# A change to a kernel

A Trainium2 kernel in raw Bass. Each change is traced through the code before it is run; then its result is given, and at the end why.

## The inputs

The reference program's inputs, by name, type and shape:

~~~text
x: float32 [4, 512, 512]
fside_BxS2xS2_0: float32 [4, 512, 512]
ctx_1024: float32 [4, 512, 256]
L0_attn_Wq: float32 [512, 512]
L0_attn_bq: float32 [512]
L0_attn_Wk: float32 [256, 512]
L0_attn_bk: float32 [256]
L0_attn_Wv: float32 [256, 512]
L0_attn_bv: float32 [256]
L0_attn_Wo: float32 [512, 512]
L0_attn_bo: float32 [512]
L0_attn_rand_matrix: float32 [16, 32]
L0_ffn_lut: float32 [16]
L0_ffn_gate_idx: int32 [1376, 512]
L0_ffn_up_idx: int32 [1376, 512]
L0_ffn_down_idx: int32 [512, 1376]
~~~

## The kernel

This version passes the check below. Parts that the changes do not touch are left out, as marked.

~~~python
from contextlib import ExitStack
import numpy as np
import concourse.bass as bass
from concourse import mybir
F32 = mybir.dt.float32
F16 = mybir.dt.float16
BF16 = mybir.dt.bfloat16
I32 = mybir.dt.int32
U16 = mybir.dt.uint16
ALU = mybir.AluOpType
ACT = mybir.ActivationFunctionType
AX = mybir.AxisListType
P = 128
B, S, D = 4, 512, 512
TILES = S // P
KD = D // P
H, HKV, DH = 16, 8, 32
E = DH // 2
HQK = H + HKV
NQK = HQK * DH
NQKV = NQK + HKV * DH
T8 = P // 16
# ... lines 23 to 26 left out
WIDTH = [min(P, HID - P * o) for o in range(OC)]
LUT = 16
WSCALE = 64.0
MAGIC = 1.5 * 2.0 ** 23
# ... lines 31 to 34 left out
TURN = float(np.float32(2 * np.pi * (1 - 4e-7)))
DEC = HID // 4
# ... lines 37 to 77 stand in the diff
        def pb(name, shape, dt):
            return ctx.enter_context(nc.psum_tensor(name, shape, dt))
        def sem(name):
            return ctx.enter_context(nc.semaphore(name))
        wqkv_h = sb("wqkv_h", [P, KD, NQKV], F16)
# ... lines 83 to 86 left out
        gate_l = sb("gate_l", [P, KD, HID], F16)
        up_h = sb("up_h", [P, KD, HID], F16)
        up_l = sb("up_l", [P, KD, HID], F16)
        down_h = sb("down_h", [P, OC, D], F16)
# ... lines 91 to 103 stand in the diff
        phalf = sb("phalf", [P, KD], F32)
        mhalf = sb("mhalf", [P, HQK], F32)
# ... lines 106 to 136 stand in the diff
        bw = sb("bw", [P, TILES * D], F32)
        mixed = sb("mixed", [P, 2, D], F32)
        wrow = sb("wrow", [P, D], F32)
        small = sb("small", [P, 64], F32)
        peak_x, peak_w = mixed[:, 0, :], mixed[:, 1, :]
# ... lines 142 to 160 left out
        sil = ffn_reg[:, OC * D:OC * D + 2 * S].rearrange("p (b s) -> p b s", b=2)
        dec_t = ffn_reg[:, 0:16 * DEC].rearrange("p (b j n) -> p b j n", b=2, j=8)
        dec_bits = ffn_reg[:, 16 * DEC:19 * DEC].bitcast(U16).rearrange("p (b j n) -> p b j n", b=2, j=3)
        dec_i = xbuf[:, 0:2 * DEC].bitcast(I32).rearrange("p (b n) -> p b n", b=2)
# ... lines 165 to 188 stand in the diff
        w_in, lut_ready = [sem("w_in_0"), sem("w_in_1")], sem("lut_ready")
        setup_p, setup_v, setup_a = sem("setup_p"), sem("setup_v"), sem("setup_a")
        cast_done, low_bit, bits_ready = sem("cast_done"), sem("low_bit"), sem("bits_ready")
        pool_pair = sem("pool_pair")
        idx_in = [sem("idx_in_0"), sem("idx_in_1")]
        pairs_done, picked, dec_hi, dec_lo = sem("pairs_done"), sem("picked"), sem("dec_hi"), sem("dec_lo")
        x_in = [sem(f"x_in_{m}") for m in range(TILES)]
        xnat_in, side_in, ctx_in = sem("xnat_in"), sem("side_in"), sem("ctx_in")
        x1_out, x1_back, x2_out = sem("x1_out"), sem("x1_back"), sem("x2_out")
        xres_in = [sem("xres_in_0"), sem("xres_in_1")]
# ... lines 199 to 214 stand in the diff
            sem("peak_ready"), sem("peakT_ready"), sem("ratio_ready"), sem("root_ready"),
            sem("smooth_ready"), sem("srow_ready"))
        steps_ready, quant_ready = sem("steps_ready"), sem("quant_ready")
        xqT_ready, wqT_ready, xqT_done, wqT_done = (
            sem("xqT_ready"), sem("wqT_ready"), sem("xqT_done"), sem("wqT_done"))
# ... lines 220 to 248 left out
                def slot(name, m=0):
                    beside(r, place(name, m), name)
# ... lines 251 to 262 left out
        def first(i):
            return isinstance(i, int) and i == 0
        def dec_target(k):
# ... lines 266 to 270 left out
            cols = slice(D // 2 * a, D // 2 * a + D // 2)
            return down_h[0:WIDTH[o], o, cols], down_l[0:WIDTH[o], o, cols], WIDTH[o], D // 2
        def ffn_bank(n, wide):
# ... lines 274 to 280 stand in the diff
                sp.dma_start(xa[:, m, :], xperm[0, P * m:P * m + P, :]).then_inc(x_in[m], 16)
            sp.dma_start(lut_sb[:], lut.rearrange("(a n) -> a n", a=1).broadcast_to([P, LUT])).then_inc(lut_in, 16)
# ... lines 283 to 296 left out
            for a in range(2):
                sp.dma_start(stage_w[a].rearrange("p (k n) -> p k n", k=2),
                             wqkv.rearrange("(a k p) n -> a p k n", a=2, p=P)[a]).then_inc(w_in[a], 16)
            sp.dma_start(stage_b[:, 0:NQKV], bqkv.rearrange("(a n) -> a n", a=1).broadcast_to([2, NQKV])).then_inc(const_in, 16)
            sp.dma_start(stage_b[:, NQKV:NQKV + D], bo.rearrange("(a n) -> a n", a=1).broadcast_to([2, D])).then_inc(const_in, 16)
            sp.dma_start(rowsel_sb, rowsel).then_inc(const_in, 16)
# ... lines 303 to 311 stand in the diff
                    load_idx(2)
            def decode(k, part):
                if part == 0:
# ... lines 315 to 326 stand in the diff
                        sp.wait_ge(norm_ready[1], TILES * (2 * i - 2) + m + 1)
                        sp.nop(nofuse=True)
                        sp.dma_start(xa[:, m, :], xperm[i, P * m:P * m + P, :]).then_inc(x_in[m], 16)
                slot("stats")
                sp.wait_ge(xT_ready, KD * (i + 1))
                sp.dma_start(xa[:], xnat[i].rearrange("(t p) d -> p t d", p=P)).then_inc(xnat_in, 16)
                slot("norm")
# ... lines 334 to 349 stand in the diff
                    sp.dma_start(x1_dram[i].rearrange("(t p) d -> t p d", p=P)[m], xa[:, m, :]).then_inc(x1_out, 16)
                slot("out")
# ... lines 352 to 358 stand in the diff
                elif step == "w_T" and r == 0:
                    sp.wait_ge(wqT_ready, 2 * i + 1)
                    sp.dma_start(ctx_sb, ctx_w[i].rearrange("(t p) d -> p t d", p=P)).then_inc(ctx_in, 16)
                elif step == "x_T" and r == 1:
# ... lines 363 to 387 left out
                        load_residual(j, m + 2)
            schedule(setup, attention, quant, decode, unit, sp)
# ... lines 390 to 396 stand in the diff
            pool.wait_ge(setup_p, 4)
            def cast(k):
# ... lines 399 to 405 left out
            def pair(k):
# ... lines 407 to 433 left out
            def attention(i, slot):
                def inverse_norms(m):
                    pool.wait_ge(n2_ready, TILES * i + m + 1)
                    nc.gpsimd.tensor_tensor(rn[:], rn[:], mhalf[:], ALU.pow).then_inc(rn_ready, 1)
                rsqrt_rows(0, i + 1)
                slot("stats")
                slot("norm")
# ... lines 441 to 456 stand in the diff
                if step == "norm2":
                    rsqrt_rows(1, 2 * i + 1)
# ... lines 459 to 471 left out
        def _(act):
            nc.scalar.preload_act_table(ACT.Silu)
            def setup(part):
# ... lines 475 to 478 left out
                elif part == 1:
                    act.wait_ge(setup_v, 1)
                    nc.scalar.activation(bias_h[:], stage_b, ACT.Copy).then_inc(setup_a, 1)
                    for a in range(2):
                        act.wait_ge(w_in[a], 16)
                        nc.scalar.activation(wqkv_h[:, 2 * a:2 * a + 2, :].rearrange("p k n -> p (k n)"), stage_w[a], ACT.Copy,
                                             scale=WSCALE).then_inc(setup_a, 1)
                else:
                    act.wait_ge(wo_in, 16)
                    nc.scalar.activation(wo_h[:].rearrange("p k n -> p (k n)"), stage_o, ACT.Copy,
                                         scale=WSCALE).then_inc(setup_a, 1)
            def pair(k, j):
                if k < CHUNKS:
# ... lines 492 to 497 left out
                    nc.scalar.activation(dec_t[0:rows, k % 2, j, 0:w], dec_low[k % 2][0:rows, 0:w], ACT.Identity,
                                         scale=lut_d[0:rows, j:j + 1],
                                         bias=lut_sb[0:rows, 2 * j:2 * j + 1]).then_inc(pairs_done, 1)
# ... lines 501 to 503 left out
            def normalize(a, n, src, dst):
                act.wait_ge(nmr_ready[a], n)
                for m in range(TILES):
                    nc.scalar.activation(dst[:, m, :], src[:, m, :], ACT.Identity, scale=rstd2[a][:, m:m + 1],
                                         bias=nmr2[a][:, m:m + 1]).then_inc(norm_ready[a], 1)
# ... lines 509 to 518 stand in the diff
                for k in range(KD):
                    act.wait_ge(xT_ready, KD * i + k + 1)
                    nc.scalar.activation(xnT[:, 0, k, :], fb[:, k, :], ACT.Copy).then_inc(xT_hi, 1)
                slot("norm")
                squares(0)
# ... lines 524 to 554 stand in the diff
                kd = (KD, KI)[r]
                if step == "norm2":
                    if not first(i):
# ... lines 558 to 581 left out
            def unit(j, u, wide):
                if u < OC:
# ... lines 584 to 587 left out
                    nc.scalar.activation(sil[0:M, u % 2, :], ffn_bank(2 * u, wide)[0:M], ACT.Silu,
                                         scale=1.0 / WSCALE).then_inc(silu_ready, 1)
# ... lines 590 to 595 left out
        def _(dve):
            V = nc.vector
            a_links, q_links = [0], [0]
            def setup(part):
                if part == 0:
                    dve.wait_ge(lut_in, 16)
                    V.tensor_scalar(lut_sb[:], lut_sb[:], WSCALE, None, ALU.mult).then_inc(lut_ready, 1)
                    dve.wait_ge(lut_ready, 1)
                    pairs = lut_sb[:].rearrange("p (j a) -> p a j", a=2)
                    V.tensor_tensor(lut_d[:], pairs[:, 1], pairs[:, 0], ALU.subtract).then_inc(lut_ready, 1)
                    bits(0)
# ... lines 607 to 623 stand in the diff
                        V.scalar_tensor_tensor(out=wqkv_l[:, half, :].rearrange("p k n -> p (k n)"), in0=stage_w[a], scalar=WSCALE,
                                               in1=wqkv_h[:, half, :].rearrange("p k n -> p (k n)"),
                                               op0=ALU.mult, op1=ALU.subtract).then_inc(setup_v, 1)
# ... lines 627 to 670 left out
            def norm_stats(a, i, n, src, link):
                stats, mv = stats2[a], mv2[a]
                if src is not None:
                    for m in range(TILES):
                        if a == 0:
                            dve.wait_ge(x_in[m], 16 * (i + 1))
                        last = V.bn_stats(stats[:, m, :], src[:, m, :])
                    link(i, last)
                else:
                    stats = x1_stats
                dve.nop(nofuse=True)
                for m in range(TILES):
                    last = V.bn_aggr(mv[:, m, :], stats[:, m, :])
# ... lines 684 to 686 left out
                V.scalar_tensor_tensor(out=nmr2[a][:], in0=mv[:, :, 0], scalar=-1.0, in1=rstd2[a][:],
                                       op0=ALU.mult, op1=ALU.mult).then_inc(nmr_ready[a], 1)
            def attention(i, slot):
# ... lines 690 to 705 stand in the diff
                norm_stats(0, i, i + 1, xa, link_a)
                slot("stats")
                for k in range(KD):
# ... lines 709 to 758 stand in the diff
                    if m < TILES:
                        dve.wait_ge(attn_ready, TILES * i + m + 1)
                        V.scalar_tensor_tensor(out=xa[:, m, :], in0=fb[:, m, :], scalar=1.0 / WSCALE, in1=xa[:, m, :],
                                               op0=ALU.mult, op1=ALU.add).then_inc(x1_ready, 1)
# ... lines 763 to 767 left out
            def quant(i, step, r):
                def link(ins):
                    link_q(i, ins)
# ... lines 771 to 839 left out
            def unit(j, u, wide):
# ... lines 841 to 845 left out
                if u > OC:
# ... lines 847 to 849 left out
                    V.scalar_tensor_tensor(out=xres[:, m % 2, :], in0=ffn_bank(m, wide), scalar=1.0 / WSCALE ** 2, in1=xres[:, m % 2, :],
                                           op0=ALU.mult, op1=ALU.add).then_inc(y_done, 1)
            schedule(setup, attention, quant, decode, unit, dve)
        @block.tensor
        def _(pe):
# ... lines 855 to 865 stand in the diff
                    for a, b in ((lh, rh), (lh, rl), (ll, rh)):
                        n += 1
                        last = T.matmul(dst, a, b, start=start and n == 1, stop=stop and n == total)
                return last
            def spread(dst, cols, blocks):
                for k in range(blocks):
                    last = T.matmul(dst[:, P * k:P * k + P], cols[:, k:k + 1].broadcast_to([P, P]), id32[:],
# ... lines 873 to 877 left out
            def attention(i, slot):
                def qkv(m):
                    n = TILES * i + m + 1
                    if m == 0:
# ... lines 882 to 887 stand in the diff
                        T.matmul(fb[:, b, :], ones2[:], bias_h[:, col], start=True, stop=False)
                        last = product(fb[:, b, :], [(xnT[:, 0, k, tok], xnT[:, 1, k, tok], wqkv_h[:, k, col],
                                                      wqkv_l[:, k, col]) for k in range(KD)], start=False)
                    last.then_inc(qkv_ready, 1)
# ... lines 892 to 895 left out
                for k in range(KD):
                    for m in range(TILES):
                        last = T.transpose(fb[:, k, P * m:P * m + P], xa[:, m, P * k:P * k + P], id32[:])
                    last.then_inc(xT_ready, 1)
                slot("norm")
                qkv(0)
# ... lines 902 to 954 stand in the diff
                    row = slice(P * m, P * m + P)
                    T.matmul(fb[:, m, :], ones2[:], bias_h[:, NQKV:NQKV + D], start=True, stop=False)
                    product(fb[:, m, :], [(oT_h[:, c, row], oT_l[:, c, row], wo_h[:, c, :], wo_l[:, c, :])
                                          for c in range(4)], start=False).then_inc(attn_ready, 1)
                slot("out")
            def quant(i, step, r):
                cols, kd = (D, INT)[r], (KD, KI)[r]
                if step == "peaks_T":
# ... lines 963 to 965 left out
                    for b, peak in enumerate((peak_x, peak_w)):
                        for k in range(kd):
                            last = T.transpose(qb[:, b, P * k:P * k + P], peak[:, P * k:P * k + P], id32[:])
# ... lines 969 to 1006 left out
            def unit(j, u, wide):
                if u < OC:
# ... lines 1009 to 1015 left out
                    for w, (wh, wl) in enumerate(((gate_h, gate_l), (up_h, up_l))):
                        last = product(ffn_bank(2 * u + w, wide)[0:WIDTH[u]],
# ... lines 1018 to 1029 left out
def kernel(**inputs):
    import concourse.bacc as bacc
    from concourse.bass_utils import run_bass_kernel_spmd
# ... lines 1033 to 1046 stand in the diff
        "side": host(inputs["fside_BxS2xS2_0"]),
        "ctx_w": host(inputs["ctx_1024"]),
        "wqkv": host(np.concatenate([np.asarray(inputs["L0_attn_Wq"]), np.asarray(inputs["L0_attn_Wk"]),
                                     np.asarray(inputs["L0_attn_Wv"])], axis=0).T),
        "bqkv": host(np.concatenate([np.asarray(inputs["L0_attn_bq"]), np.asarray(inputs["L0_attn_bk"]),
# ... lines 1052 to 1064 stand in the diff
    }
    nc = bacc.Bacc("TRN2", target_bir_lowering=False, num_devices=1)
    args = {k: nc.dram_tensor(k, a.shape, mybir.dt.from_np(a.dtype), kind="ExternalInput").ap()
            for k, a in arrays.items()}
    out = nc.dram_tensor("out", (B, S, D), F32, kind="ExternalOutput").ap()
    decoder_kernel(nc, out=out, **args)
    got = run_bass_kernel_spmd(nc, [arrays], core_ids=[0])
    return got.results[0]["out"]
~~~

## The check

Each version is built for the chip and then run in the instruction-level simulator with its race detector on. The run must end, and the outputs must be finite and agree with the reference within bounds. A version can fail by a data race, a semaphore race, a deadlock, NaN or inf, wrong values, a read of memory that it has not written, or a refusal by the build. The simulator fills memory that was never written with NaN and refuses most reads of bytes that still belong to an earlier tile.

## Change 1, to the kernel above

~~~diff
--- before.py
+++ after.py
@@ -37,41 +37,41 @@
 GU_CHUNKS = 2 * KD * HID // DEC
 CHUNKS = GU_CHUNKS + 2 * OC
 UNITS = OC + 1 + TILES
-A_LINKS = 22
+A_LINKS = 6
 Q_LINKS = 23
-PLACES = ("q_T", "q_split", "angles", "features", "features_half", "features_T", "scores", "scores_split", "mix")
+PLACES = ("rot", "n2", "proj", "angles", "scores", "mask", "mix")
 AFTER = 4 + len(PLACES) * TILES
 BEFORE = -1
 def place(name, m=0):
     return {"stats": 0, "norm": 1, "qkv": 2, "out": AFTER - 1}.get(name, 3 + len(PLACES) * m + (PLACES.index(name) if name in PLACES else 0))
 STEPS = [
-    ("norm2", 0, BEFORE), ("peak_x", 0, place("norm")), ("peak_w", 0, place("q_split", 0)),
-    ("peaks_T", 0, place("features_T", 0)), ("factors", 0, place("features_T", 0)),
+    ("norm2", 0, BEFORE), ("peak_x", 0, place("norm")), ("peak_w", 0, place("n2", 0)),
+    ("peaks_T", 0, place("angles", 0)), ("factors", 0, place("angles", 0)),
     ("spread", 0, place("scores", 0)), ("scale_x", 0, place("scores", 0)), ("scale_w", 0, place("mix", 0)),
-    ("round_x", 0, place("mix", 0)), ("ints_x", 0, place("q_split", 1)), ("round_w", 0, place("q_split", 1)),
-    ("ints_w", 0, place("angles", 1)), ("x_T", 0, place("features_half", 1)), ("w_T", 0, place("scores_split", 1)),
-    ("product_a", 0, place("mix", 1)), ("product_b", 0, place("q_split", 2)), ("peak_x", 1, place("q_split", 2)),
-    ("peak_w", 1, place("features_T", 2)), ("peaks_T", 1, place("scores_split", 2)),
-    ("factors", 1, place("scores_split", 2)), ("spread", 1, place("mix", 2)), ("scale_x", 1, place("mix", 2)),
-    ("scale_w", 1, place("q_split", 3)), ("round_x", 1, place("q_split", 3)), ("ints_x", 1, place("q_split", 3)),
-    ("round_w", 1, place("q_split", 3)), ("ints_w", 1, place("angles", 3)), ("x_T", 1, place("features", 3)),
-    ("w_T", 1, place("features_T", 3)), ("product_a", 1, place("scores", 3)), ("product_b", 1, place("mix", 3)),
+    ("round_x", 0, place("mix", 0)), ("ints_x", 0, place("n2", 1)), ("round_w", 0, place("n2", 1)),
+    ("ints_w", 0, place("proj", 1)), ("x_T", 0, place("angles", 1)), ("w_T", 0, place("mask", 1)),
+    ("product_a", 0, place("mix", 1)), ("product_b", 0, place("n2", 2)), ("peak_x", 1, place("n2", 2)),
+    ("peak_w", 1, place("angles", 2)), ("peaks_T", 1, place("mask", 2)),
+    ("factors", 1, place("mask", 2)), ("spread", 1, place("mix", 2)), ("scale_x", 1, place("mix", 2)),
+    ("scale_w", 1, place("n2", 3)), ("round_x", 1, place("n2", 3)), ("ints_x", 1, place("n2", 3)),
+    ("round_w", 1, place("n2", 3)), ("ints_w", 1, place("proj", 3)), ("x_T", 1, place("proj", 3)),
+    ("w_T", 1, place("angles", 3)), ("product_a", 1, place("scores", 3)), ("product_b", 1, place("mix", 3)),
     ("norm3", 0, place("mix", 3)), ("u_T_a", 0, place("out")), ("u_T_b", 0, AFTER)]
 UNIT_PLACE = [
-    BEFORE, place("stats"), place("qkv"), place("q_split", 0), place("features_T", 0), place("scores_split", 0),
-    place("q_split", 1), place("features_T", 1), place("scores_split", 1), place("q_split", 2),
-    place("scores_split", 2), place("mix", 2), place("angles", 3), place("scores_split", 3), place("mix", 3),
+    BEFORE, place("stats"), place("qkv"), place("n2", 0), place("angles", 0), place("mask", 0),
+    place("n2", 1), place("angles", 1), place("mask", 1), place("n2", 2),
+    place("mask", 2), place("mix", 2), place("proj", 3), place("mask", 3), place("mix", 3),
     place("out")]
 PARTS = 3
 SETUP_AT = (BEFORE, place("norm"), place("scores", 0))
 DECODE_AT = [
-    {"before": 0, "stats": 3, "norm": 3, "qkv": 3, "q_T": 1, "q_split": 2, "angles": 3, "features": 1,
-     "features_half": 1, "features_T": 1, "scores": 1, "scores_split": 3, "mix": 3, "out": 5, "after": 3},
-    {"before": 7, "stats": 3, "norm": 3, "qkv": 3, "q_T": 1, "q_split": 2, "angles": 1, "features": 1,
-     "features_half": 3, "features_T": 1, "scores": 1, "scores_split": 3, "mix": 2, "out": 6, "after": 0},
+    {"before": 0, "stats": 3, "norm": 3, "qkv": 3, "rot": 2, "n2": 3, "proj": 3, "angles": 2,
+     "scores": 1, "mask": 3, "mix": 2, "out": 5, "after": 3},
+    {"before": 7, "stats": 3, "norm": 3, "qkv": 3, "rot": 2, "n2": 2, "proj": 2, "angles": 3,
+     "scores": 1, "mask": 3, "mix": 2, "out": 6, "after": 0},
 ]
-def decoder_kernel(nc, xperm, xnat, side, ctx_w, wqkv, bqkv, wo, bo, rt, lut, gidx, uidx, didx,
-                   cosT, sinT, mask, ident, rowsel, out):
+def decoder_kernel(nc, xperm, xnat, side, ctx_w, wqkv, bqkv, wo, bo, rcos, rsin, lut, gidx, uidx, didx,
+                   cosT, sinT, mask, ident, rowsel, rsign, quarter, out):
     with ExitStack() as ctx:
         def sb(name, shape, dt):
             return ctx.enter_context(nc.sbuf_tensor(name, shape, dt))
@@ -91,13 +91,16 @@
         down_l = sb("down_l", [P, OC, D], F16)
         bias_h = sb("bias_h", [2, NQKV + D], F16)
         ones2 = sb("ones2", [2, P], F16)
-        rbd_h = sb("rbd_h", [P, 4 * E], F16)
-        rbd_l = sb("rbd_l", [P, 4 * E], F16)
+        rc_sb = sb("rc_sb", [P, P], F32)
+        rs_sb = sb("rs_sb", [P, P], F32)
+        rsign_sb = sb("rsign_sb", [P, 1], F32)
+        quarter_sb = sb("quarter_sb", [1, P], F32)
+        quarter_h = sb("quarter_h", [1, P], F16)
+        row1 = sb("row1", [1, 512], F16)
         cos_sb = sb("cos_sb", [P, TILES, DH], F32)
         sin_sb = sb("sin_sb", [P, TILES, DH], F32)
         mask_sb = sb("mask_sb", [P, 4], F32)
         id32 = sb("id32", [P, P], F32)
-        id16 = sb("id16", [P, P], F16)
         idb = sb("idb", [P, P], BF16)
         lut_sb = sb("lut_sb", [P, LUT], F32)
         lut_d = sb("lut_d", [P, LUT // 2], F32)
@@ -106,31 +109,26 @@
         xa = sb("xa", [P, TILES, D], F32)
         xnT = sb("xnT", [P, 2, KD, S], F16)
         rn = sb("rn", [P, HQK], F32)
-        region = sb("region", [P, 9216], F32)
+        region = sb("region", [P, 7936], F32)
         at = [0]
         def carve(words, dt=F32):
             a = region[:, at[0]:at[0] + words]
             at[0] += words
-            assert at[0] <= 9216, at
+            assert at[0] <= 7936, at
             return a if dt == F32 else a.bitcast(dt)
-        qc = carve(NQK).rearrange("p (h d) -> p h d", h=HQK)
-        qs = carve(NQK).rearrange("p (h d) -> p h d", h=HQK)
-        turns = carve(NQK).rearrange("p (h s e) -> p h s e", h=HQK, s=2)
-        sq = turns.rearrange("p h s e -> p h (s e)")
-        wrapped = carve(NQK).rearrange("p (h s e) -> p h s e", h=HQK, s=2)
-        feat = region[:, 0:2 * NQK].bitcast(F16).rearrange("p (h a f) -> p h a f", h=HQK, a=4)
-        feat_q, feat_k = feat[:, 0:H], feat[:, H:HQK]
-        qT_h = carve(NQK // 2, F16).rearrange("p (b t) -> p b t", b=HQK // 4)
-        qT_l = carve(NQK // 2, F16).rearrange("p (b t) -> p b t", b=HQK // 4)
-        fqT = carve(H * P // 2, F16).rearrange("p (h t) -> p h t", h=H)
-        fkT = carve(HKV * P // 2, F16)
+        def heads(a):
+            return a.rearrange("p (h d) -> p h d", h=HQK)
+        sq = carve(NQK).rearrange("p (h d) -> p h d", h=HQK)
+        qn = carve(NQK)
+        qT = carve(NQK)
+        qcos = carve(NQK)
+        qsin = carve(NQK)
+        whole = carve(NQK)
+        feat = qn
         am = carve(512)
-        am_h = carve(256, F16)
-        am_l = carve(256, F16)
         vtok = carve(256)
-        vrel = carve(256).rearrange("p (t d) -> p t d", t=T8)
-        v_h = carve(128, F16).rearrange("p (t d) -> p t d", t=T8)
-        v_l = carve(128, F16).rearrange("p (t d) -> p t d", t=T8)
+        vrel = carve(512).rearrange("p (b t d) -> p b t d", b=2, t=T8)
+        assert at[0] == 5888
         oT_h = carve(1024, F16).rearrange("p (c r) -> p c r", c=4)
         oT_l = carve(1024, F16).rearrange("p (c r) -> p c r", c=4)
         bx = sb("bx", [P, TILES * D], F32)
@@ -165,24 +163,20 @@
         dec_low = [xbuf[:, 2 * DEC:5 * DEC // 2].bitcast(U16), ffn_reg[:, 19 * DEC:20 * DEC - DEC // 2].bitcast(U16)]
         dec_cast = xbuf[:, 5 * DEC // 2:3 * DEC].bitcast(U16)
         stage_w = (bx[:], bw[:])
-        stage_o = region[:, 7168:7168 + KD * D]
+        stage_o = region[:, 5888:5888 + KD * D]
         stage_b = region[0:2, 0:NQKV + D]
         rowsel_sb = region[0:2, NQKV + D:NQKV + D + 1]
-        stage_r = wrow[:, 0:4 * E]
         fb = pb("fb", [P, 4, 512], F32)
         qb = pb("qb", [P, 2, 512], F32)
         cb = pb("cb", [P, 2, 512], F32)
         fbf = fb[:].rearrange("p b n -> p (b n)")
         qk_psum = fbf[:, 0:NQK].rearrange("p (h d) -> p h d", h=HQK)
         v_psum = fbf[:, NQK:NQKV]
-        qT_psum = fbf[:, 1024:1024 + NQK].rearrange("p (b t) -> p b t", b=HQK // 4)
-        proj_psum = fb[:, 2, 0:HQK * E].rearrange("p (h e) -> p h e", h=HQK)
-        fqT_psum = fb[:, 2, :].bitcast(F16).rearrange("p (h t) -> p h t", h=H // 2)
-        fkT_psum = fb[:, 3, :].bitcast(F16).rearrange("p (g t) -> p g t", g=HKV)
-        score_psum = fb[:, 3, :]
-        mix_psum = fb[:, 2, :].rearrange("p (t h c) -> p t h c", t=T8, h=H)
+        turn_psum = fbf[:, 1024:1024 + NQK]
+        score_psum = fb[:, 2, :]
+        mix_psum = fb[:, 3, :].rearrange("p (t h c) -> p t h c", t=T8, h=H)
         intsT_psum = qb[:].rearrange("p b n -> p (b n)").bitcast(BF16).rearrange("p (k s) -> p k s", k=4)
-        vscr = nc.dram_tensor("vscr", (TILES, P, HKV * DH), F32, kind="Internal").ap()
+        vscr = nc.dram_tensor("vscr", (TILES, 4, HKV, DH, DH), F32, kind="Internal").ap()
         x1_dram = nc.dram_tensor("x1_dram", (B, S, D), F32, kind="Internal").ap()
         x2_dram = nc.dram_tensor("x2_dram", (B, S, D), F32, kind="Internal").ap()
         const_in, wo_in, r_in, lut_in = sem("const_in"), sem("wo_in"), sem("r_in"), sem("lut_in")
@@ -199,16 +193,13 @@
         var_ready, rstd_ready, nmr_ready, norm_ready = (
             [sem(f"{n}_{a}") for a in "aq"] for n in ("var_ready", "rstd_ready", "nmr_ready", "norm_ready"))
         xT_ready, xT_hi, xT_lo = sem("xT_ready"), sem("xT_hi"), sem("xT_lo")
-        qkv_ready, sq_ready, v_ready, rope_parts, rot_ready, n2_ready, rn_ready = (
-            sem("qkv_ready"), sem("sq_ready"), sem("v_ready"), sem("rope_parts"), sem("rot_ready"),
-            sem("n2_ready"), sem("rn_ready"))
-        qT_ready, qT_hi, qT_lo = sem("qT_ready"), sem("qT_hi"), sem("qT_lo")
-        proj_ready, turns_ready, sine_ready, feat_hi, feat_ready = (
-            sem("proj_ready"), sem("turns_ready"), sem("sine_ready"), sem("feat_hi"), sem("feat_ready"))
-        fT_ready, fT_rest, fkT_ready, fqT_done, fkT_done = (
-            sem("fT_ready"), sem("fT_rest"), sem("fkT_ready"), sem("fqT_done"), sem("fkT_done"))
-        score_ready, masked, am_hi, am_lo = sem("score_ready"), sem("masked"), sem("am_hi"), sem("am_lo")
-        v_out, v_back, v_hi, v_lo = sem("v_out"), sem("v_back"), sem("v_hi"), sem("v_lo")
+        qkv_ready, sq_ready, v_ready, n2_ready, rn_ready = (
+            sem("qkv_ready"), sem("sq_ready"), sem("v_ready"), sem("n2_ready"), sem("rn_ready"))
+        qn_ready, qT_ready, qcos_ready, qsin_ready = sem("qn_ready"), sem("qT_ready"), sem("qcos_ready"), sem("qsin_ready")
+        turn_ready, whole_ready, part_ready, feat_ready = (
+            sem("turn_ready"), sem("whole_ready"), sem("part_ready"), sem("feat_ready"))
+        score_ready, masked = sem("score_ready"), sem("masked")
+        v_out, v_back = sem("v_out"), [sem("v_back_0"), sem("v_back_1")]
         mix_ready, o_hi, o_lo = sem("mix_ready"), sem("o_hi"), sem("o_lo")
         attn_ready, x1_ready, x1_stats_ready = sem("attn_ready"), sem("x1_ready"), sem("x1_stats_ready")
         peak_ready, peakT_ready, ratio_ready, root_ready, smooth_ready, srow_ready = (
@@ -274,7 +265,9 @@
             n = n % (4 if wide else 2)
             return cb[:, n, :] if n < 2 else fb[:, n, :]
         def o_rows(oT, m):
-            return oT.rearrange("p c (h t) -> p t h c", h=H)[:, T8 * m:T8 * m + T8]
+            return oT.rearrange("p c (h t) -> p c h t", h=H)[:, :, :, T8 * m:T8 * m + T8]
+        def mix_rows():
+            return mix_psum.rearrange("p t h c -> p c h t")
         @block.sync
         def _(sp):
             for m in range(TILES):
@@ -303,9 +296,10 @@
             sp.dma_start(cos_sb[:], cosT).then_inc(const_in, 16)
             sp.dma_start(sin_sb[:], sinT).then_inc(const_in, 16)
             sp.dma_start(mask_sb[:], mask).then_inc(const_in, 16)
-            sp.wait_ge(setup_p, 1)
-            for b in range(4):
-                sp.dma_start(stage_r[DH * b:DH * b + DH, E * b:E * b + E], rt).then_inc(r_in, 16)
+            sp.dma_start(rc_sb[:], rcos).then_inc(r_in, 16)
+            sp.dma_start(rs_sb[:], rsin).then_inc(r_in, 16)
+            sp.dma_start(rsign_sb[:], rsign).then_inc(r_in, 16)
+            sp.dma_start(quarter_sb[:], quarter).then_inc(r_in, 16)
             sp.dma_start(stage_o.rearrange("p (k n) -> p k n", k=KD), wo.rearrange("(k p) n -> p k n", p=P)).then_inc(wo_in, 16)
             def setup(part):
                 if part == 0:
@@ -315,12 +309,16 @@
                     load_idx(k + 3)
             def attention(i, slot):
                 def relayout(m):
-                    sp.wait_ge(v_ready, TILES * i + m + 1)
-                    sp.dma_start(vscr[m], vtok).then_inc(v_out, 16)
-                    sp.wait_ge(v_out, 16 * (TILES * i + m + 1))
-                    if m or not first(i):
-                        sp.wait_ge(v_lo, TILES * i + m)
-                    sp.dma_start(vrel, vscr[m].rearrange("(t r) (g d) -> (r g) t d", t=T8, g=HKV)).then_inc(v_back, 16)
+                    n = TILES * i + m + 1
+                    sp.wait_ge(v_ready, n)
+                    for q in range(4):
+                        sp.dma_start(vscr[m, q].rearrange("g x d -> x g d"), vtok[DH * q:DH * q + DH].rearrange(
+                            "p (g d) -> p g d", g=HKV)).then_inc(v_out, 16)
+                    sp.wait_ge(v_out, 64 * n)
+                    if m >= 2 or not first(i):
+                        sp.wait_ge(mix_ready, n - 2)
+                    sp.nop(nofuse=True)
+                    sp.dma_start(vrel[:, m % 2], vscr[m].rearrange("q g (c t) d -> (q g c) t d", c=4)).then_inc(v_back[m % 2], 16)
                 if not first(i):
                     sp.wait_ge(x1_out, 16 * TILES * i)
                     for m in range(TILES):
@@ -334,16 +332,14 @@
                 relayout(0)
                 slot("qkv")
                 for m in range(TILES):
-                    slot("q_T", m)
-                    slot("q_split", m)
-                    slot("angles", m)
-                    slot("features", m)
-                    slot("features_half", m)
-                    slot("features_T", m)
+                    slot("rot", m)
                     if m + 1 < TILES:
                         relayout(m + 1)
+                    slot("n2", m)
+                    slot("proj", m)
+                    slot("angles", m)
                     slot("scores", m)
-                    slot("scores_split", m)
+                    slot("mask", m)
                     slot("mix", m)
                 for m in range(TILES):
                     sp.wait_ge(x1_ready, TILES * i + m + 1)
@@ -352,7 +348,7 @@
             def quant(i, step, r):
                 if step == "norm2":
                     if first(i):
-                        sp.wait_ge(setup_v, 9)
+                        sp.wait_ge(setup_v, 8)
                     else:
                         sp.wait_ge(uT_ready, KD * i)
                     sp.dma_start(bw4, side[i].rearrange("(t p) d -> p t d", p=P)).then_inc(side_in, 16)
@@ -390,7 +386,7 @@
             sp.wait_ge(out_done, 16 * TILES * B)
         @block.gpsimd
         def _(pool):
-            nc.gpsimd.memset(stage_r, 0.0).then_inc(setup_p, 1)
+            nc.gpsimd.memset(row1[:], 1.0).then_inc(setup_p, 1)
             nc.gpsimd.memset(ones2[:], 1.0).then_inc(setup_p, 1)
             nc.gpsimd.memset(phalf[:], 0.5).then_inc(setup_p, 1)
             nc.gpsimd.memset(mhalf[:], -0.5).then_inc(setup_p, 1)
@@ -441,16 +437,20 @@
                 inverse_norms(0)
                 slot("qkv")
                 for m in range(TILES):
-                    slot("q_T", m)
-                    slot("q_split", m)
-                    slot("angles", m)
-                    slot("features", m)
-                    slot("features_half", m)
-                    slot("features_T", m)
+                    n = TILES * i + m + 1
+                    pool.wait_ge(qT_ready, n)
+                    if m or not first(i):
+                        pool.wait_ge(turn_ready, n - 1)
+                    nc.gpsimd.tensor_tensor(heads(qsin), heads(qT), sin_sb[:, m, :].unsqueeze(1).broadcast_to([P, HQK, DH]),
+                                            ALU.mult).then_inc(qsin_ready, 1)
+                    slot("rot", m)
                     if m + 1 < TILES:
                         inverse_norms(m + 1)
+                    slot("n2", m)
+                    slot("proj", m)
+                    slot("angles", m)
                     slot("scores", m)
-                    slot("scores_split", m)
+                    slot("mask", m)
                     slot("mix", m)
                 slot("out")
             def quant(i, step, r):
@@ -509,10 +509,10 @@
             def attention(i, slot):
                 def squares(m):
                     n = TILES * i + m + 1
-                    act.wait_ge(rope_parts, n)
+                    act.wait_ge(qkv_ready, n)
                     nc.scalar.activation(sq, qk_psum, ACT.Square).then_inc(sq_ready, 1)
                     if m or not first(i):
-                        act.wait_ge(v_out, 16 * (n - 1))
+                        act.wait_ge(v_out, 64 * (n - 1))
                     nc.scalar.activation(vtok, v_psum, ACT.Copy, scale=1.0 / WSCALE).then_inc(v_ready, 1)
                 normalize(0, i + 1, xa, xa)
                 slot("stats")
@@ -524,31 +524,20 @@
                 slot("qkv")
                 for m in range(TILES):
                     n = TILES * i + m + 1
-                    act.wait_ge(qT_ready, n)
-                    nc.scalar.activation(qT_h, qT_psum, ACT.Copy).then_inc(qT_hi, 1)
-                    slot("q_T", m)
-                    slot("q_split", m)
-                    act.wait_ge(turns_ready, n)
-                    nc.scalar.activation(turns, wrapped, ACT.Sin, scale=-TURN).then_inc(sine_ready, 1)
-                    act.wait_ge(sine_ready, n)
-                    nc.scalar.activation(feat[:, :, 0, :], turns.rearrange("p h s e -> p h (s e)"), ACT.Copy).then_inc(feat_hi, 1)
-                    slot("angles", m)
-                    act.wait_ge(v_back, 16 * n)
-                    nc.scalar.activation(v_h, vrel, ACT.Copy).then_inc(v_hi, 1)
-                    slot("features", m)
-                    act.wait_ge(fkT_ready, n)
-                    nc.scalar.activation(fkT.rearrange("p (u c g) -> p g u c", g=HKV, c=4),
-                                         fkT_psum.rearrange("p g (u c) -> p g u c", c=4), ACT.Copy).then_inc(fkT_done, 1)
-                    slot("features_half", m)
-                    slot("features_T", m)
+                    slot("rot", m)
                     if m + 1 < TILES:
                         squares(m + 1)
-                    act.wait_ge(masked, n)
-                    nc.scalar.activation(am_h, am, ACT.Copy).then_inc(am_hi, 1)
+                    slot("n2", m)
+                    act.wait_ge(turn_ready, n)
+                    nc.scalar.activation(whole, turn_psum, ACT.Copy, bias=MAGIC).then_inc(whole_ready, 1)
+                    slot("proj", m)
+                    act.wait_ge(part_ready, n)
+                    nc.scalar.activation(feat, whole, ACT.Sin, scale=-TURN).then_inc(feat_ready, 1)
+                    slot("angles", m)
                     slot("scores", m)
-                    slot("scores_split", m)
+                    slot("mask", m)
                     act.wait_ge(mix_ready, n)
-                    nc.scalar.activation(o_rows(oT_h, m), mix_psum, ACT.Copy).then_inc(o_hi, 1)
+                    nc.scalar.activation(o_rows(oT_h, m), mix_rows(), ACT.Copy).then_inc(o_hi, 1)
                     slot("mix", m)
                 slot("out")
             def quant(i, step, r):
@@ -607,17 +596,14 @@
                 elif part == 1:
                     dve.wait_ge(const_in, 16 * 7)
                     V.tensor_scalar(stage_b, stage_b, WSCALE, None, ALU.mult).then_inc(setup_v, 1)
-                    V.tensor_copy(id16[:], id32[:]).then_inc(setup_v, 1)
                     V.tensor_copy(idb[:], id32[:]).then_inc(setup_v, 1)
                     dve.wait_ge(r_in, 64)
-                    V.tensor_scalar(stage_r, stage_r, float(1 / (2 * np.pi)), None, ALU.mult).then_inc(setup_v, 1)
-                    dve.wait_ge(setup_v, 4)
-                    V.tensor_copy(rbd_h[:], stage_r).then_inc(setup_v, 1)
+                    V.tensor_scalar(rc_sb[:], rc_sb[:], float(1 / (2 * np.pi)), None, ALU.mult).then_inc(setup_v, 1)
+                    V.tensor_scalar(rs_sb[:], rs_sb[:], rsign_sb[:], float(1 / (2 * np.pi)), ALU.mult, ALU.mult).then_inc(setup_v, 1)
+                    V.tensor_copy(quarter_h[:], quarter_sb[:]).then_inc(setup_v, 1)
                     dve.wait_ge(setup_a, 1)
                     V.scalar_tensor_tensor(out=bias_h[:], in0=bias_h[:], scalar=rowsel_sb, in1=stage_b,
                                            op0=ALU.mult, op1=ALU.add).then_inc(setup_v, 1)
-                    dve.wait_ge(setup_v, 6)
-                    V.tensor_tensor(rbd_l[:], stage_r, rbd_h[:], ALU.subtract).then_inc(setup_v, 1)
                     for a in range(2):
                         dve.wait_ge(setup_a, 2 + a)
                         half = slice(2 * a, 2 * a + 2)
@@ -690,16 +676,8 @@
                 a_links[0] = 0
                 def link(ins):
                     link_a(i, ins)
-                def rope(m):
+                def norms(m):
                     n = TILES * i + m + 1
-                    dve.wait_ge(qkv_ready, n)
-                    cosm = cos_sb[:, m, :].unsqueeze(1).broadcast_to([P, HQK, DH])
-                    sinm = sin_sb[:, m, :].unsqueeze(1).broadcast_to([P, HQK, DH])
-                    V.tensor_tensor(qc, qk_psum, cosm, ALU.mult)
-                    V.tensor_tensor(qs[:, :, 0:E], qk_psum[:, :, E:DH], sinm[:, :, 0:E], ALU.mult)
-                    V.tensor_tensor(qs[:, :, E:DH], qk_psum[:, :, 0:E], sinm[:, :, E:DH], ALU.mult).then_inc(rope_parts, 1)
-                    dve.wait_ge(rope_parts, n)
-                    V.tensor_tensor(qc, qc, qs, ALU.add).then_inc(rot_ready, 1)
                     dve.wait_ge(sq_ready, n)
                     link(V.tensor_reduce(rn[:], sq, AX.X, ALU.add))
                     V.tensor_scalar(rn[:], rn[:], (WSCALE * EPS_NORM) ** 2, None, ALU.max).then_inc(n2_ready, 1)
@@ -709,50 +687,37 @@
                     dve.wait_ge(xT_hi, KD * i + k + 1)
                     V.tensor_tensor(xnT[:, 1, k, :], fb[:, k, :], xnT[:, 0, k, :], ALU.subtract).then_inc(xT_lo, 1)
                 slot("norm")
-                rope(0)
+                norms(0)
                 slot("qkv")
                 for m in range(TILES):
                     n = TILES * i + m + 1
-                    slot("q_T", m)
-                    dve.wait_ge(qT_hi, n)
-                    V.tensor_tensor(qT_l, qT_psum, qT_h, ALU.subtract).then_inc(qT_lo, 1)
-                    slot("q_split", m)
-                    dve.wait_ge(proj_ready, n)
                     dve.wait_ge(rn_ready, n)
-                    link(V.tensor_tensor(turns[:, :, 0, :], proj_psum, rn[:].unsqueeze(2).broadcast_to([P, HQK, E]), ALU.mult))
-                    link(V.tensor_scalar(turns[:, :, 1, :], turns[:, :, 0, :], 0.25, None, ALU.add))
-                    link(V.tensor_scalar(wrapped, turns, MAGIC, None, ALU.add))
-                    flat = "p h s e -> p (h s e)"
-                    V.scalar_tensor_tensor(out=wrapped.rearrange(flat), in0=wrapped.rearrange(flat), scalar=MAGIC,
-                                           in1=turns.rearrange(flat), op0=ALU.subtract, op1=ALU.subtract).then_inc(turns_ready, 1)
+                    V.tensor_tensor(heads(qn), qk_psum, rn[:].unsqueeze(2).broadcast_to([P, HQK, DH]), ALU.mult).then_inc(qn_ready, 1)
+                    dve.wait_ge(qn_ready, n)
+                    if m or not first(i):
+                        dve.wait_ge(qsin_ready, n - 1)
+                    V.transpose(qT, qn).then_inc(qT_ready, 1)
+                    dve.wait_ge(qT_ready, n)
+                    if m or not first(i):
+                        dve.wait_ge(turn_ready, n - 1)
+                    V.tensor_tensor(heads(qcos), heads(qT), cos_sb[:, m, :].unsqueeze(1).broadcast_to([P, HQK, DH]),
+                                    ALU.mult).then_inc(qcos_ready, 1)
+                    slot("rot", m)
+                    if m + 1 < TILES:
+                        norms(m + 1)
+                    slot("n2", m)
+                    dve.wait_ge(whole_ready, n)
+                    V.scalar_tensor_tensor(out=whole, in0=whole, scalar=MAGIC, in1=turn_psum,
+                                           op0=ALU.subtract, op1=ALU.subtract).then_inc(part_ready, 1)
+                    slot("proj", m)
                     slot("angles", m)
-                    dve.wait_ge(feat_hi, n)
-                    sines = turns.rearrange("p h s e -> p h (s e)")
-                    V.tensor_tensor(feat_q[:, :, 2, :], sines[:, 0:H], feat_q[:, :, 0, :], ALU.subtract)
-                    link(V.tensor_tensor(feat_k[:, :, 1, :], sines[:, H:HQK], feat_k[:, :, 0, :], ALU.subtract))
-                    pair = feat_q.rearrange("p h (b a) f -> p h b a f", a=2)
-                    V.tensor_copy(pair[:, :, :, 1, :], pair[:, :, :, 0, :])
-                    V.tensor_copy(feat_k[:, :, 2:4, :], feat_k[:, :, 0:2, :]).then_inc(feat_ready, 1)
-                    dve.wait_ge(v_hi, n)
-                    V.tensor_tensor(v_l, vrel, v_h, ALU.subtract).then_inc(v_lo, 1)
-                    slot("features", m)
-                    dve.wait_ge(fT_ready, n)
-                    V.tensor_copy(fqT[:, 0:H // 2, :], fqT_psum).then_inc(fqT_done, 1)
-                    slot("features_half", m)
-                    dve.wait_ge(fT_rest, n)
-                    V.tensor_copy(fqT[:, H // 2:H, :], fqT_psum).then_inc(fqT_done, 1)
-                    slot("features_T", m)
-                    if m + 1 < TILES:
-                        rope(m + 1)
                     dve.wait_ge(score_ready, n)
                     V.tensor_tensor(am.rearrange("p (x c) -> p x c", c=4), score_psum.rearrange("p (x c) -> p x c", c=4),
                                     mask_sb[:].unsqueeze(1).broadcast_to([P, P, 4]), ALU.mult).then_inc(masked, 1)
                     slot("scores", m)
-                    dve.wait_ge(am_hi, n)
-                    V.tensor_tensor(am_l, am, am_h, ALU.subtract).then_inc(am_lo, 1)
-                    slot("scores_split", m)
+                    slot("mask", m)
                     dve.wait_ge(o_hi, n)
-                    V.tensor_tensor(o_rows(oT_l, m), mix_psum, o_rows(oT_h, m), ALU.subtract).then_inc(o_lo, 1)
+                    V.tensor_tensor(o_rows(oT_l, m), mix_rows(), o_rows(oT_h, m), ALU.subtract).then_inc(o_lo, 1)
                     slot("mix", m)
                 dve.wait_ge(xnat_in, 16 * (i + 1))
                 for m in range(TILES + 1):
@@ -855,11 +820,11 @@
             T = nc.tensor
             def setup(part):
                 if part == 1:
-                    pe.wait_ge(setup_v, 9)
+                    pe.wait_ge(setup_v, 8)
                     pe.wait_ge(setup_a, 3)
                     pe.wait_ge(setup_p, 4)
                 elif part == 2:
-                    pe.wait_ge(setup_v, 10)
+                    pe.wait_ge(setup_v, 9)
             def product(dst, parts, start=True, stop=True):
                 n, total = 0, 3 * len(parts)
                 for lh, ll, rh, rl in parts:
@@ -882,6 +847,7 @@
                         pe.wait_ge(xT_lo, KD * (i + 1))
                     else:
                         pe.wait_ge(v_ready, n - 1)
+                        pe.wait_ge(qn_ready, n - 1)
                     tok = slice(P * m, P * m + P)
                     for b in range(2):
                         col = slice(512 * b, 512 * b + 512)
@@ -902,53 +868,40 @@
                 slot("qkv")
                 for m in range(TILES):
                     n = TILES * i + m + 1
-                    pe.wait_ge(rot_ready, n)
+                    slot("rot", m)
+                    if m + 1 < TILES:
+                        qkv(m + 1)
+                    slot("n2", m)
+                    pe.wait_ge(qcos_ready, n)
+                    pe.wait_ge(qsin_ready, n)
                     if m:
                         pe.wait_ge(o_lo, n - 1)
-                    for b in range(HQK // 4):
-                        last = T.transpose(qT_psum[:, b, :], qc[:, 4 * b:4 * b + 4, :].rearrange("p h d -> p (h d)"), id32[:])
-                    last.then_inc(qT_ready, 1)
-                    slot("q_T", m)
-                    slot("q_split", m)
-                    pe.wait_ge(qT_lo, n)
-                    for b in range(HQK // 4):
-                        last = product(fb[:, 2, 64 * b:64 * b + 64], [(qT_h[:, b, :], qT_l[:, b, :], rbd_h[:], rbd_l[:])])
-                    last.then_inc(proj_ready, 1)
-                    if m + 1 < TILES:
-                        qkv(m + 1)
-                    slot("angles", m)
-                    slot("features", m)
+                    pe.nop(nofuse=True)
+                    for lo, hi in ((0, 512), (512, NQK)):
+                        T.matmul(turn_psum[:, lo:hi], quarter_h[:], row1[:, 0:hi - lo], start=True, stop=False)
+                        T.matmul(turn_psum[:, lo:hi], rc_sb[:], qcos[:, lo:hi], start=False, stop=False)
+                        last = T.matmul(turn_psum[:, lo:hi], rs_sb[:], qsin[:, lo:hi], start=False, stop=True)
+                    last.then_inc(turn_ready, 1)
+                    slot("proj", m)
                     pe.wait_ge(feat_ready, n)
-                    for h in range(H // 2):
-                        last = T.transpose(fqT_psum[:, h, :], feat_q[:, h].rearrange("p a f -> p (a f)"), id16[:])
-                    last.then_inc(fT_ready, 1)
-                    for g in range(HKV):
-                        last = T.transpose(fkT_psum[:, g, :], feat_k[:, g].rearrange("p a f -> p (a f)"), id16[:])
-                    last.then_inc(fkT_ready, 1)
-                    slot("features_half", m)
-                    pe.wait_ge(fqT_done, 2 * n - 1)
-                    for h in range(H // 2):
-                        last = T.transpose(fqT_psum[:, h, :], feat_q[:, H // 2 + h].rearrange("p a f -> p (a f)"), id16[:])
-                    last.then_inc(fT_rest, 1)
-                    slot("features_T", m)
-                    pe.wait_ge(fqT_done, 2 * n)
-                    pe.wait_ge(fkT_done, n)
                     for t in range(T8):
                         for q in range(4):
-                            u = 4 * t + q
-                            last = T.matmul(score_psum[DH * q:DH * q + DH, 64 * t:64 * t + 64], fkT[:, DH * u:DH * u + DH],
-                                            fqT[:, :, 4 * u:4 * u + 4], start=True, stop=True)
+                            r = slice(DH * q, DH * q + DH)
+                            last = T.matmul(score_psum[r, 64 * t:64 * t + 64], feat[r, H * DH + t:NQK:T8],
+                                            feat[r, t:H * DH:T8], start=True, stop=True)
                     last.then_inc(score_ready, 1)
+                    slot("angles", m)
                     slot("scores", m)
-                    slot("scores_split", m)
-                    pe.wait_ge(v_lo, n)
-                    pe.wait_ge(am_lo, n)
+                    pe.wait_ge(v_back[m % 2], 16 * (TILES // 2 * i + m // 2 + 1))
+                    pe.wait_ge(masked, n)
                     pe.nop(nofuse=True)
                     for t in range(T8):
                         for q in range(4):
-                            r, x = slice(DH * q, DH * q + DH), slice(64 * t, 64 * t + 64)
-                            last = product(fb[r, 2, x], [(v_h[r, t, :], v_l[r, t, :], am_h[r, x], am_l[r, x])])
+                            r = slice(DH * q, DH * q + DH)
+                            last = T.matmul(fb[r, 3, 64 * t:64 * t + 64], vrel[r, m % 2, t, :], am[r, 64 * t:64 * t + 64],
+                                            start=True, stop=True)
                     last.then_inc(mix_ready, 1)
+                    slot("mask", m)
                     slot("mix", m)
                 pe.wait_ge(o_lo, TILES * (i + 1))
                 for m in range(TILES):
@@ -1033,14 +986,20 @@
     def host(a):
         return np.ascontiguousarray(np.asarray(a))
     x = host(inputs["x"])
-    order = np.arange(S).reshape(S // 16, 4, 4).transpose(0, 2, 1).reshape(-1)
+    order = np.arange(S).reshape(TILES, T8, 4, 4).transpose(0, 3, 2, 1).reshape(-1)
     inv_freq = (1.0 / np.float32(10000.0) ** (np.arange(0, DH, 2, dtype=np.float32) / np.float32(DH))).astype(np.float32)
     freqs = np.arange(S, dtype=np.float32)[:, None] * inv_freq[None, :]
     emb = np.concatenate([freqs, freqs], axis=1).astype(np.float32)
-    sign = np.where(np.arange(DH) < E, -1.0, 1.0).astype(np.float32)
+    rt = np.asarray(inputs["L0_attn_rand_matrix"]).T
+    rt2 = np.concatenate([rt, rt], axis=1)
+    def blocks(a):
+        big = np.zeros((P, P), a.dtype)
+        for q in range(4):
+            big[DH * q:DH * q + DH, DH * q:DH * q + DH] = a
+        return big
     def table(a):
-        return host(a.astype(np.float32)[order].reshape(TILES, P, DH).transpose(1, 0, 2))
-    token = np.arange(P) // HKV % 4
+        return host(a.astype(np.float32)[order].reshape(TILES, 4, DH, DH).transpose(1, 3, 0, 2).reshape(P, TILES, DH))
+    token = np.arange(P) % 4
     arrays = {
         "xperm": host(x[:, order, :]),
         "xnat": x,
@@ -1052,13 +1011,16 @@
                                      np.asarray(inputs["L0_attn_bv"])])),
         "wo": host(np.asarray(inputs["L0_attn_Wo"]).T),
         "bo": host(inputs["L0_attn_bo"]),
-        "rt": host(np.asarray(inputs["L0_attn_rand_matrix"]).T),
+        "rcos": host(blocks(rt2)),
+        "rsin": host(blocks(np.concatenate([rt2[E:DH], rt2[0:E]], axis=0))),
+        "rsign": host(np.where(np.arange(P) % DH < E, 1.0, -1.0).astype(np.float32).reshape(P, 1)),
+        "quarter": host((np.arange(P) % DH >= E).astype(np.float32).reshape(1, P) / 4.0),
         "lut": host(inputs["L0_ffn_lut"]),
         "gidx": host(np.asarray(inputs["L0_ffn_gate_idx"]).T),
         "uidx": host(np.asarray(inputs["L0_ffn_up_idx"]).T),
         "didx": host(np.asarray(inputs["L0_ffn_down_idx"]).T),
         "cosT": table(np.cos(emb)),
-        "sinT": table(np.sin(emb) * sign),
+        "sinT": table(np.sin(emb)),
         "mask": host((token[:, None] == np.arange(4)[None, :]).astype(np.float32) / 16.0),
         "ident": np.eye(P, dtype=np.float32),
         "rowsel": np.array([[0.0], [-1.0]], np.float32),
~~~

### Trace

1. The hunks in order.
 - Constants: `A_LINKS` 22 to 6, new `PLACES`, `STEPS`, `UNIT_PLACE`, `DECODE_AT`.
 - Buffers: `rc_sb`, `rs_sb`, `rsign_sb`, `quarter_*`, `row1` in; `rbd_*`, `id16` out. `region` becomes 7936 words with a new carve. `turn_psum`, `score_psum`, `mix_psum` are laid over fb banks 2 and 3. `vscr` has a new shape.
 - Semaphores: the rope and feature-transpose chains go; `qn_ready`, `qcos_ready`, `qsin_ready`, `turn_ready`, `whole_ready`, `part_ready` and two `v_back` come.
 - SP: new constants and `relayout`. Pool: `row1` memset, `qsin`. ACT: `squares`, `whole`, `feat`, `o_rows`. DVE: setup, `norms`, `qn`, transpose, `qcos`, part, mask. PE: qkv wait, turn, scores, mix.
 - Host: `order`, block matrices, tables, `token`.

2. Link and decode counts. Visible old links per tile are 1+3+1 = 5, so 20 and 2 in the rest give 22. New: 1 per tile, 4+2 = 6. Decode row one per tile was 1+2+3+1+1+1+1+3+3 = 16 and is 2+3+3+2+1+3+2 = 16. Row two was 15 and is 2+2+2+3+1+3+2 = 15. The totals are kept.

3. Setup counts. `setup_v`: stage_b 1, idb 2, rc 3, rs 4, quarter 5, bias_h 6, wqkv_l 7 and 8, then 9 in part 2. PE waits 8 and 9, SP waits 8 for `bw`. `r_in` gets four DMAs, 64, as waited. `setup_p` still has four memsets. The PE therefore reads `rc_sb`, `rs_sb`, `quarter_h` and `row1` after their writers. Waits in the omitted lines cannot be checked.

4. Carve. Six times 768 is 4608, am to 5120, vtok to 5376, vrel to 5888, oT_h to 6912, oT_l to 7936. `stage_o` is 5888..7936, over both oT halves. Can ACT write `oT_h` before DVE has read `stage_o` in setup part 2? DVE does that in slot "scores" of tile 0, after `masked`. PE runs `slot("scores", m)` with `pe.wait_ge(setup_v, 9)` before the mix matmuls, and ACT waits `mix_ready`. Ordered. `stage_b` and `rowsel_sb` (0..1537) lie over sq, qn and one word of qT; these are written only after qkv, which waits setup_v 8. SBUF use falls: region loses 5120 bytes, the new tables take less.

5. Tile chain, i=0, m=0 (n=1). PE qkv(0) writes banks 0 and 1. ACT Square gives sq_ready 1. DVE reduces, Pool gives rn_ready 1, DVE writes `qn`, waits qn_ready 1, transposes to `qT`, waits qT_ready 1, writes `qcos`. Pool waits qT_ready 1 and writes `qsin`; `sin_sb` reaches Pool through the DVE wait on const_in. PE issues qkv(1) after v_ready 1 and qn_ready 1, then waits qcos_ready 1 and qsin_ready 1. ACT makes `whole`, DVE the fraction, ACT `feat`, PE scores, DVE `am`, PE mix, ACT o_hi, DVE o_lo.

6. Reuse at m=1 and at the last tile, i=3, m=3 (n=16). `feat` is `qn`: does DVE overwrite it under the score matmuls? DVE waited score_ready n-1 first. `qT` waits qsin_ready n-1. `qcos` and `qsin` wait turn_ready n-1. `whole` is rewritten by ACT after `turn_ready` n, which PE raises behind its wait for `feat_ready` n-1, hence after the Sin read. `am` is rewritten after o_hi n-1, hence after mix. `sq` is rewritten after qkv_ready n, whose PE wait includes qn_ready n-1, behind the reduce on DVE. All hold.

7. PSUM banks 2 and 3. `turn_psum` is 1024..1792: pieces of 512 in bank 2 and 256 in bank 3, each opened by `start=True`. The next turn waits `o_lo` n-1. Scores overwrite bank 2 only after feat_ready, behind both reads of turn. Mix overwrites bank 3 after `masked`. At m=0 of a later batch, xT_lo covers the transposes' readers. Each 32-row score or mix matmul writes its own quadrant, so the `start` clears stay inside quadrant × bank, as the Trainium skill's PSUM page states, and nothing accumulates across them.

8. Banks 0 and 1. The wait on `rope_parts` is gone. ACT's `vtok` copy reads bank 1, and DVE's `qn` reads `qk_psum` in banks 0 and 1. Are these ordered? For m+1, ACT runs squares(m+1) before `whole_ready` n, which DVE waits before reaching qn(m+1): ordered. For m=0, `rn_ready` follows only Square, not the copy. The columns differ and both are reads, so no bytes can be spoiled by a write. The skill's PSUM page counts read against read as a collision if simultaneous. The copy follows Square at once on ACT, while DVE still has a 768-element reduce, a max and a Pool pow to pass; by batch two `v_out` is long full. Overlap in time is remote; an order by semaphore is not printed. This stays open as a risk.

9. V relayout. Four DMAs give 64 per tile, waited as 64n. `vrel[:, m % 2]` waits mix_ready n-2 from m=2 on. PE waits `v_back[m % 2]` at 16·(2i + m//2 + 1): 16, 16, 32, 32 in batch 0 and 128 for i=3, m=3. Only one load per parity is in flight. `vtok` is rewritten after 64·(n-1). `vscr` reuse follows the earlier mix through the qkv chain.

10. Deadlock by slot order. PE runs "mask" after mix and "angles" after scores, whereas DVE and ACT run "mask" before o_lo and o_hi. Mix needs only `masked` and `v_back`, both issued before those slots. PE slot "proj" follows turn; DVE's follows part, which needs ACT's `whole`, issued before ACT's slot. No cycle appears.

11. Index check. Order gives position 32q+8c+t the token 16(8m+t)+4c+q. After the 32×32 DVE transpose, partition is 32q+d and column 32h+x, matching `table` of shape (4, d, TILES, x). Slice `t::8` yields (g, c), so score partition is 32q+4g+c; `vrel` loads (q g c), and the mask is `arange % 4`. Output row h·32+8m+t and feature 128c+32q+d agree with token%16 = 4c+q.

12. Arithmetic. For d<16 the sine term is +rt[d+16]·q[d], for d≥16 it is −rt[d−16]·q[d]; `rsin` and `rsign` give just that. `quarter` adds 0.25 for the cosine half. round−turn times −TURN gives the wanted angle. Rotation keeps the norm, so the squares of unrotated q serve.

13. Operands. Pool touches SBUF only; DVE's fraction has one PSUM input; K=1 fp16 and fp32 matmuls each have matching operand types; `Copy` takes an immediate bias. Nothing here is illegal under the skill's text.

14. Weighing. Counts, aliases, waits and layout all close. The riskiest new access is DVE's read of `qk_psum` into `qn` for m=0 beside ACT's `v_psum` copy: a read against a read on other columns, spaced by the sq, n2, rn chain. PE's overwrite of those banks is closed by `pe.wait_ge(qn_ready, n - 1)`. The forecast is a pass, with a bank conflict as the leading alternative.

Verdict before the run: it passes the check (chance of passing: 73 in 100).

### Result

The version failed with a data race.

~~~text
PsumBankConflict: PSUM bank conflict (core 0): DVE READ(fb) and the earlier Activation READ(fb) both use PSUM bank 1, partitions 0-31, and nothing orders them: the earlier instruction is Activation instruction #34 and engine DVE is only synchronized with Activation instructions through #33.
Prior Instruction I-1372 : ACT Activation out=[dt.float32@region_set+5120:[[7936, 128], [1, 256]]] in=[dt.float32@fb_set+768:[[2048, 128], [1, 256]], 0, 0.015625, 0] func=ActivationFunctionType.Copy  update:S[v_ready]++1
Current Instruction I-3109 : DVE TensorTensor wait:S[rn_ready]>=1 out=[dt.float32@region_set+768:[[7936, 128], [1, 768]]] in=[dt.float32@fb_set:[[2048, 128], [1, 768]], dt.float32@rn_set:[[24, 128], [1, 24], [0, 32]]] op=AluOpType.mult  update:S[qn_ready]++1
~~~

## Trying a fix

Step 8 found this. DVE I-3109 waits only `rn_ready` 1, so it knows Activation through #33; #34, I-1372, is the `vtok` copy reading bank 1. DVE must wait for `v_ready` n before writing `qn`, which keeps the copy's place on ACT.

~~~diff
--- before.py
+++ after.py
@@ -693,4 +693,5 @@
                     n = TILES * i + m + 1
                     dve.wait_ge(rn_ready, n)
+                    dve.wait_ge(v_ready, n)
                     V.tensor_tensor(heads(qn), qk_psum, rn[:].unsqueeze(2).broadcast_to([P, HQK, DH]), ALU.mult).then_inc(qn_ready, 1)
                     dve.wait_ge(qn_ready, n)
~~~

`v_ready` rises once per tile at the completion of the copy, so value n names exactly the copy that shares bank 1 with this read. That copy needs only `qkv_ready` n and `v_out` 64·(n-1), neither of which depends on `qn` of tile n, so no cycle appears. No count or space changes. The remaining risk is a second fault behind the first, in left-out setup waits, the relayout or the numeric bounds; the printed chains close, so a pass is likelier. Chance of passing: 77 in 100.

The patched version passed the check.

The pass confirms that ordering `qn` behind the `vtok` copy ends the reported conflict and that no further fault shows in the check; the patched version was not run on a chip. The patch cures the fault. It gives up the chance of the `qn` multiply running beside that copy. For m from 1 on, `whole_ready` of the previous tile already gave this order, so the new wait adds none there.

## Why change 1 failed

Two engines may not be in one PSUM bank and quadrant at once, reads and disjoint columns included, by the Trainium skill's PSUM page. Before the change, `act.wait_ge(rope_parts, n)` held the copy behind DVE's reads. On a chip, an overlap would raise the error and mostly return wrong data; whether the two reads would overlap in time was not measured.

The trace in hindsight. Step 8 reached the exact pair and left it open; the error was in how it and step 14 weighed it. "both are reads, so no bytes can be spoiled by a write" treats the hazard as one of bytes. The PSUM page cited in the same step says that colliding readers mostly get wrong data, at disjoint columns too.

"Overlap in time is remote" put durations in place of an order, while the check asks whether anything orders the accesses. Step 8 had already written that "an order by semaphore is not printed", which no delay makes good. Step 14's summary that "Counts, aliases, waits and layout all close" was false for the waits.

Step 8 also noted that the wait on `rope_parts` was gone, but did not ask what order it had supplied.

To carry over. When a change moves a PSUM read past another engine's reads of the same bank and quadrant, find the semaphore raised by that engine's last access there, or by a later compute instruction or drain of that engine; an increment from an earlier instruction, disjoint columns or a long delay between them orders nothing.
